# A change to a kernel

A Trainium2 kernel in Tile. Each change is traced through the code before it is run; then its result is given, and at the end why.

## The inputs

From the reference program:

~~~python
kernel_name = 'mk_conv_preact_d4_conv_nhwc16_321fe6'
~~~

The reference program's inputs, by name, type and shape:

~~~text
x: float32 [1024, 16, 16, 16]
L0_conv_core0: float32 [1, 16, 16, 16]
L0_conv_core1: float32 [16, 16, 16, 16]
L0_conv_core2: float32 [16, 16, 16, 1]
L1_conv_conv1_w: float32 [16, 1, 3, 3]
L1_conv_conv1_b: float32 [16]
L1_conv_conv2_w: float32 [16, 1, 3, 3]
L1_conv_conv2_b: float32 [16]
L1_conv_fc0_w: float32 [128, 48]
L1_conv_fc0_b: float32 [128]
L1_conv_fc1_w: float32 [16, 128]
L1_conv_fc1_b: float32 [16]
L2_conv_filters: float32 [3, 3, 16, 16]
L2_conv_bias: float32 [16]
L3_conv_conv1_w: float32 [16, 1, 3, 3]
L3_conv_conv1_b: float32 [16]
L3_conv_conv2_w: float32 [16, 1, 3, 3]
L3_conv_conv2_b: float32 [16]
L3_conv_fc0_w: float32 [128, 48]
L3_conv_fc0_b: float32 [128]
L3_conv_fc1_w: float32 [16, 128]
L3_conv_fc1_b: float32 [16]
~~~

## The kernel

This version passes the check below. Parts that the changes do not touch are left out, as marked.

~~~python
from collections import defaultdict
from contextlib import ExitStack
import concourse.bass as bass
import concourse.tile as tile
from concourse import mybir
from concourse._compat import with_exitstack
from concourse.masks import make_identity
F32 = mybir.dt.float32
BF16 = mybir.dt.bfloat16
AF = mybir.ActivationFunctionType
ALU = mybir.AluOpType
AX = mybir.AxisListType
ENG = mybir.EngineType
ORDERED = {ENG.PE, ENG.DVE, ENG.Activation, ENG.Pool, ENG.SP}
PSUM = bass.MemoryType.PSUM
B, S, C = 1024, 16, 16
P = 128
NB = 512
NCH = B // NB
NL = 32
HID = 128
GN_EPS = 1e-5
ALIVE = 0.1
TERMS = [
# ... lines 25 to 34 left out
XPATS = [(0, 1), (2, None), (None, 0), (1, 2)]
# ... lines 36 to 50 left out
TRIPLES = [
# ... lines 52 to 56 left out
NSLOT = 24
def triple(wo):
    k, w = divmod(3 * wo, S)
    if w >= S - 2:
        n = 2 if w == S - 1 else 3
        return n, 12 + 3 * n
    return w % 2, 6 * k + 3 * (w % 2)
def channel(q, k, g):
    return 12 * q + 3 * ((k - g) % 4) + k
@with_exitstack
def conv_preact_kernel(ctx: ExitStack, tc: tile.TileContext, a: dict, out: bass.AP):
    nc = tc.nc
    V, A, G, T = nc.vector, nc.scalar, nc.gpsimd, nc.tensor
    ctx.enter_context(tc.manual_schedule(engines=ORDERED))
    const = ctx.enter_context(tc.tile_pool(name="const", bufs=1))
    big = ctx.enter_context(tc.tile_pool(name="big", bufs=1))
    dram = ctx.enter_context(tc.tile_pool(name="dram", bufs=1, space=bass.MemoryType.DRAM))
    XN = [big.tile([P, NL, NB], F32, tag=f"xn{i}", name=f"xn{i}") for i in range(2)]
    xf = [
        [dram.tile([8, 4, P, NB], F32, tag=f"xf{l}_{n}", name=f"xf{l}_{n}") for n in range(NCH)]
        for l in range(5)
    ]
    xf[3] = xf[2]
    xr = [dram.tile([2, S, P, NB], F32, tag=f"xr{n}", name=f"xr{n}") for n in range(NCH)]
    pool = {}
    def stage(es, sb, ps):
        for key, sizes, kw in (("sb", sb, {}), ("ps", ps, {"space": PSUM})):
            p = es.enter_context(
                tc.tile_pool(name=f"{key}{len(pool)}", bufs=1, reuse_waits="tile", **kw)
            )
            pool[key] = p, sizes
        pool[len(pool)] = None
    def work(shape, tag, name, dt=F32):
        p, sizes = pool["sb"]
        return p.tile(shape, dt, tag=tag, name=name, bufs=sizes[tag])
    def bank(shape, tag, name):
        p, sizes = pool["ps"]
        return p.tile(shape, F32, tag=tag, name=name, bufs=sizes[tag])
    def psum(shape, name):
        return bank(shape, shared[0], name)
    flip, on_vector, shared = [0], [False], ["m"]
    def evac(dst, src):
        flip[0] ^= 1
        if flip[0] and not on_vector[0]:
            A.copy(dst, src)
        else:
            V.tensor_copy(dst, src)
    ident = const.tile([P, P], F32, tag="ident", name="ident")
    make_identity(nc, ident)
    def cst(name, shape, dt=F32):
        return const.tile(shape, dt, tag=name, name=name)
# ... lines 108 to 120 left out
        rows = slice(64 * hf, 64 * hf + 64)
# ... lines 122 to 155 left out
    def nca_weights(pre, room):
        L = {}
        fz = dram.tile([3, S + 2, HID], F32, tag=pre + "fz", name=pre + "fz")
        L["wy"] = wy = dram.tile([3, 4, 2, S, NSLOT, HID], F32, tag=pre + "wy", name=pre + "wy")
        L["pack"] = dram.tile([P, 833], F32, tag=pre + "pk", name=pre + "pk")
        flat = room.rearrange("p n b -> p (n b)")
        def tmp(rows, line, lo, n):
            return flat[0:rows, NB * line + lo : NB * line + lo + n]
        fc0n, fc1n = tmp(HID, 0, 0, 48), tmp(16, 0, 64, HID)
# ... lines 165 to 167 left out
        fs = tmp(96, 5, 0, S * HID)
# ... lines 169 to 205 left out
        def dense0():
            pt = psum([16, 3, HID], pre + "pt")
            for s in range(3):
                T.transpose(pt[:, s], fc0n[:, 16 * s : 16 * s + 16], ident)
            evac(fc0t, pt.rearrange("p s k -> p (s k)"))
            G.dma_start(
                fz[:, 1 : S + 1].rearrange("s h k -> h s k"), fc0t.rearrange("p (s k) -> p s k", s=3)
            )
            G.dma_start(fz[:, 0], zero[0:3])
            G.dma_start(fz[:, S + 1], zero[0:3])
        def bias_lines():
            pf = psum([48, 3 * HID], pre + "pf")
            T.matmul(pf, ones, fc0t, start=True, stop=True)
            V.tensor_scalar(fcb, pf, cb, None, ALU.mult)
        def bias_rows():
            pb = psum([HID, 256], pre + "pb")
            for s in range(3):
                T.matmul(
                    pb, fcb[:, HID * s : HID * s + HID], ind[:, s], start=s == 0, stop=s == 2
                )
            V.tensor_scalar(pk[:, 513:769], pb, b0, None, ALU.add)
        def dense1():
            pt = psum([P, 16], pre + "pt1")
            T.transpose(pt, fc1n, ident[0:16, 0:16])
            V.memset(pk[:, 769:833], 0.0)
            for par in range(2):
                evac(pk[:, 769 + 48 * par : 785 + 48 * par], pt)
        def xpats():
            xw = pk[:, 0:512].rearrange("p (n k) -> p n k", n=4)
            for n, pat in enumerate(XPATS):
                for v, s in enumerate(pat):
                    if s is not None:
                        G.dma_start(xw[16 * v : 16 * v + 16, n], fz[s, 1 : S + 1])
            for g in range(1, 4):
                G.dma_start(pk[32 * g : 32 * g + 32, 0:513], pk[0:32, 0:513])
            G.dma_start(L["pack"], pk)
        def taps():
            for n, terms in enumerate(TERMS):
                for s, kw in terms:
                    rows = slice(32 * s, 32 * s + 3)
                    V.tensor_copy(tk[rows, n], tc3[rows, :, kw])
            for s in range(3):
                for kh in range(3):
                    G.dma_start(
                        fs[32 * s + kh : 32 * s + kh + 1],
                        fz[s, 2 - kh : 18 - kh].rearrange("h k -> (h k)").unsqueeze(0),
                    )
# ... lines 253 to 272 left out
        def slots(n, i):
            return [6 * k + 3 * n + i for k in range(3)] if n < 2 else [12 + 3 * n + i]
        turn = [0]
        def fold(n):
            steps = []
            for f in range(2):
                uses = []
                for m, pats in enumerate(TRIPLES):
                    for i, pat in enumerate(pats):
                        over = m == 2 and i > 0 or m == 3 and i > 1
                        if over == bool(f):
                            for v in range(2):
                                if pat[v] == n:
                                    ks = range(3) if m < 2 else [m - 2]
                                    uses += zip(ks, slots(m, i), [v] * 3)
                if not uses:
                    continue
                e = fold_e[turn[0]]
                turn[0] ^= 1
                def half(a2, f=f, e=e):
                    pe = psum([P, NB], pre + "pe")
                    for hh in range(2):
                        h0 = NB * (2 * hh + a2)
                        T.matmul(
                            pe[64 * hh : 64 * hh + 36], tp[:, n, f], fs[:, h0 : h0 + NB],
                            start=True, stop=True,
                        )
                    for hh in range(2):
                        rows = slice(64 * hh, 64 * hh + 36)
                        evac(e[rows, NB * a2 : NB * a2 + NB], pe[rows])
                def send(e=e, uses=uses):
                    for k, s, v in uses:
                        for hh in range(2):
                            r0 = 64 * hh + 12 * k
                            G.dma_start(
                                wy.rearrange("q g v h s k -> v s (q g) h k")[
                                    v, s, :, 8 * hh : 8 * hh + 8
                                ],
                                e[r0 : r0 + 12].rearrange("p (h k) -> p h k", h=8),
                            )
                steps += [lambda half=half: half(0), lambda half=half: half(1), send]
            return steps
        steps = [inputs, dense0, bias_lines, bias_rows, dense1, taps, order, xpats]
        return L, steps + [x for n in range(len(TERMS)) for x in fold(n)]
    b2 = cst("b2", [P, 1])
    convw = cst("convw", [P, 448])
    def conv_weights():
        room = work([P, 2, NB], "t4", "convn").rearrange("p a b -> p (a b)")
        fn = room[:, 0:384].rearrange("p (y w o) -> p y w o", y=3, w=8)
        hn = room[:, 384:400]
        fw = convw[:, 0:384].rearrange("p (y w o v) -> p y w o v", y=3, w=4, v=2)
        hw = convw[:, 384:448].rearrange("p (e o v) -> p e o v", e=2, v=2)
        V.memset(room[:, 0:400], 0.0)
        V.memset(hw, 0.0)
        f = a["L2_conv_filters"]
        with nc.allow_non_contiguous_dma(reason="weights"):
            for w in range(8):
                for kw in range(3):
                    if 0 <= w + kw - 1 < 8:
                        wi = w + kw - 1
                        G.dma_start(
                            fn[32 * (wi // 2) + wi % 2 : 32 * (wi // 2) + 32 : 2, :, w],
                            f[:, kw].rearrange("y i o -> i y o"),
                        )
            for wh in range(2):
                for y in range(3):
                    r0 = 64 * wh + 16 * y
                    G.dma_start(hn[r0 : r0 + 16], f[y, 2 - 2 * wh])
            for m in range(4):
                for v in range(2):
                    G.dma_start(
                        b2[32 * m + v : 32 * m + 32 : 2], a["L2_conv_bias"].unsqueeze(1)
                    )
        def spread():
            for y in range(3):
                V.tensor_copy(fw[:, y], fn[:, y].rearrange("p (w v) o -> p w o v", v=2))
            for wh in range(2):
                rows = slice(64 * wh, 64 * wh + 64)
                for e in range(2):
                    V.tensor_copy(hw[rows, e, :, 1 - wh], hn[rows])
                V.memset(hw[64 * wh : 64 * wh + 16, 1], 0.0)
        return spread
    g_dram = dram.tile([2, 4, 2, 2 * S, S, P], F32, tag="g_dram", name="g_dram")
    c_dram = dram.tile([2, 16, 512], F32, tag="c_dram", name="c_dram")
    m_dram = dram.tile([16, P, 2, NB], F32, tag="m_dram", name="m_dram")
    PRODUCTS = [
        (4, (0, 0), {(1, 0): 1, (1, 1): -1}),
        (3, (1, 0), {(0, 0): 1, (1, 0): 1}),
        (5, (1, 1), {(0, 1): 1, (0, 0): -1}),
        (0, (0, 1), {(0, 1): 1, (1, 1): 1}),
        (6, 0, {(0, 0): 1, (1, 1): 1}),
        (2, 1, {(1, 1): 1}),
        (1, 2, {(0, 0): 1}),
    ]
    MIXED = [(4, 2, 3, 1), (5, 0, 1, 1), (6, 0, 3, 1), (2, 2, 0, -1), (1, 1, 3, -1)]
    def part_tile(p):
        flat = XN[p % 2].rearrange("p n b -> p (n b)")
        x = flat[:, 0:8192].rearrange("p (b t n i) -> p b t n i", b=2, t=4, n=2)
        e = flat[:, 8192:14336].rearrange("p (k t i) -> p k t i", k=3, t=4)
        return x, e
    mr = XN[0].rearrange("p n b -> p (n b)")[:, 14336:16384].rearrange("p (k n i) -> p k n i", k=2, n=2)
    def train_setup(room):
        c1t = room[0:16, 0:4096].rearrange("p (h i w a k) -> p h i w a k", h=2, i=S, w=4, a=2)
        ra = [room[0:16, 4096 + 512 * a2 : 4608 + 512 * a2].rearrange("p (s m b f) -> p s m b f", s=2, m=2, b=2) for a2 in range(2)]
        c0 = room[0:16, 5888:6144].rearrange("p (i o) -> p i o", o=S)
        c1n = work([P, 2, NB], "t4", "core1")[:, 0].rearrange("p (t f) -> p t f", t=2)
        r = work([P, NB], "n", "cores")
# ... lines 380 to 390 left out
        def cores():
            for h in range(2):
                for i2 in range(0, S, 4):
                    pt = bank([16, 4, P], "w", "pc1")
                    for j in range(4):
                        T.transpose(pt[:, j], c1n[:, h, 16 * (i2 + j) : 16 * (i2 + j) + 16], ident)
                    A.copy(c1t[:, h, i2 : i2 + 4].rearrange("p i w a k -> p i (w a k)"), pt)
            pt = bank([16, 2, P], "w", "pc0")
            for t in range(2):
                T.transpose(pt[:, t], c0n[:, t], ident)
# ... lines 401 to 405 left out
        def sums():
            c = c0.rearrange("p (b s t) o -> p s b (t o)", b=2, s=2)
            for a2 in range(2):
                G.memset(ra[a2], 0.0)
                G.tensor_copy(ra[a2][:, :, a2], c)
                G.dma_start(c_dram[a2], ra[a2].rearrange("p s m b f -> p (s m b f)"))
            st0["R"] = work([P, 2, 256], "R", "R")
            for g in range(4):
                G.dma_start(
                    st0["R"][32 * g : 32 * g + 32].rearrange("p s f -> p (s f)"),
                    c_dram.rearrange("a k f -> (a k) f"),
                )
        def gs(h, ih, o, ni, tag):
            if (h, ih, o) not in st0:
                if ih:
                    g = work([P, 2, NB], "t4", "g")
# ... lines 422 to 426 left out
            g, i2 = st0[h, ih, o]
            pg = bank([P, ni, 8, S], tag, "pg")
            for j in range(ni):
                T.matmul(
                    pg[:, j], c1t[:, h, 8 * ih + i2 + j].rearrange("p w a k -> p (w a k)"),
                    c2[:, P * o : P * o + P], start=True, stop=True,
                )
            A.copy(
                g[:, :, 16 * i2 : 16 * (i2 + ni)].rearrange("p o (j i) -> p j o i", j=ni), pg
            )
            st0[h, ih, o][1] += ni
            if i2 + ni == 8:
                nc.sync.dma_start(
                    g_dram[ih, 2 * h : 2 * h + 2, :, :, 8 * o : 8 * o + 8].rearrange(
                        "w v k o f -> (w v k) o f"
                    ),
                    g,
                )
        def all_gs(ih, tag):
            return [
                (1, lambda h=h, o=o: gs(h, ih, o, 4, tag)) for h in range(2) for o in range(2) for _ in range(2)
            ]
        return [cores, sums] + all_gs(0, "w"), all_gs(1, "m")
    def line_sum(parts, name, own, dear=False):
        st = {}
        def first():
            if own:
                st["t"] = parts[0]()
                return add(parts[1])()
            st["t"] = work([P, 2, NB], "t4", name)
            V.tensor_tensor(st["t"], parts[0](), parts[1](), ALU.add)
        def add(p):
            return lambda: V.tensor_tensor(st["t"], st["t"], p(), ALU.add)
        def last():
            st["s"] = work([P, NB], "s", name + "s")
            V.tensor_tensor(st["s"], st["t"][:, 0], st["t"][:, 1], ALU.add)
        x = 1.2 if dear else 0.0
        return st, [(1.2 + 2 * x, first)] + [(1.2 + x, add(p)) for p in parts[2:]] + [(0.8, last)]
    def squares(X, l0, n, on_act):
        def piece(l):
            def go():
                q = work([P, 2, NB], "t4", "sq")
                if on_act:
                    A.activation(q, X[:, l : l + 2], AF.Square)
                else:
                    V.tensor_tensor(q, X[:, l : l + 2], X[:, l : l + 2], ALU.mult)
                return q
            return go
        return [piece(l) for l in range(l0, l0 + n, 2)]
    def each(X, l0, n, m, op):
        def piece(l):
            def go():
                part = X[:, l : l + 2]
                V.tensor_tensor(part, part, m().unsqueeze(1).broadcast_to([P, 2, NB]), op)
            return (1.2, go)
        return [piece(l) for l in range(l0, l0 + n, 2)]
    def by_rows(steps):
        return [steps[8 * wh + h] for h in range(8) for wh in range(2)]
    def held(st, q=0):
        def copy():
            st["m", q] = work([P, NB], "s", "m")
            A.copy(st["m", q], st["p"])
        return (0, copy)
    def woven(steps, *more):
        out = []
        for i, step in enumerate(steps):
            out.append(step)
            out += [(0, x) if callable(x) else x for n, x in more if n == i + 1]
        return out
    def rstd(st, rows=slice(0, P)):
        def root():
            st["t"] = work([P, NB], "s", "t")
            A.activation(st["t"][rows], st["ve"][rows], AF.Sqrt)
        def newton():
            ve, t = st["ve"][rows], st["t"][rows]
            st["r"] = work([P, NB], "n", "r")
            r = st["r"][rows]
            V.reciprocal(r, t)
            V.tensor_tensor(t, r, r, ALU.mult)
            V.tensor_tensor(t, t, ve, ALU.mult)
            V.tensor_scalar(t, t, -0.5, 1.5, ALU.mult, ALU.add)
            V.tensor_tensor(r, r, t, ALU.mult)
        return [2, root, 3, (6, newton)]
    def norm_lines(X, on_act=True):
        parts = [lambda l=l: X[:, l : l + 2] for l in range(0, NL, 2)]
        s1, steps = line_sum(parts, "s1", False)
        s2, more = line_sum(squares(X, 0, NL, on_act), "s2", True, not on_act)
        st = {}
        def mean():
            st["p"] = psum([P, NB], "pmean")
            T.matmul(st["p"], gm_wc, s1["s"], start=True, stop=True)
        def var():
            st["v"] = psum([P, NB], "pvar")
            T.matmul(st["v"], gm_wc, s2["s"], start=True, stop=True)
        def keep():
            st["ve"] = work([P, NB], "n", "ve")
            V.tensor_scalar(st["ve"], st["v"], GN_EPS, None, ALU.add)
        steps = steps + [5, mean, 2, held(st), 2] + each(X, 0, NL, lambda: st["m", 0], ALU.subtract)
        steps += more + [5, var, 2, keep] + rstd(st)
        return steps + by_rows(each(X, 0, NL, lambda: st["r"], ALU.mult))
    def parts_cw(X, on_act):
        st = {}
        N = defaultdict(list)
        for q in range(4):
# ... lines 531 to 537 left out
            def mean_q(s1=s1):
                st["p"] = psum([P, NB], "pmean")
                T.matmul(st["p"], gm_cw, s1["s"], start=True, stop=True)
            def var_q(rows=rows, s2=s2):
                st["v"] = psum([P, NB], "pvar")
                T.matmul(
                    st["v"][rows], gv_cw.rearrange("p f j -> p (f j)"), s2["s"],
                    start=True, stop=True,
                )
            def keep_q(rows=rows):
                if "ve" not in st:
                    st["ve"] = work([P, NB], "n", "ve")
                V.tensor_scalar(st["ve"][rows], st["v"][rows], GN_EPS, None, ALU.add)
            def spread_q(rows=rows):
                st["p"] = psum([P, NB], "pr")
                T.matmul(st["p"], sel[rows], st["r"][rows], start=True, stop=True)
# ... lines 554 to 560 left out
    def alone(N, q):
        return (
            N["sums"][q] + [3, N["mean"][q], 1, N["held"][q], 1] + N["sq"][q]
            + [3, N["var"][q], 1, N["keep"][q]]
        )
    def norm_cw(X, on_act):
        st, N = parts_cw(X, on_act)
        sums, sq, hold = N["sums"], N["sq"], N["held"]
        mean, var, keep, spread = N["mean"], N["var"], N["keep"], N["spread"]
        steps = sums[0] + woven(sums[1], (2, mean[0]), (3, hold[0])) + [1] + sq[0]
        for q in (1, 2):
            steps += woven(
                sums[q + 1], (1, var[q - 1]), (3, keep[q - 1]), (3, mean[q]), (4, hold[q])
            ) + [2] + sq[q][:4]
            if q == 1:
                steps += sq[q][4:]
        steps += woven(sq[2][4:], (2, mean[3]), (3, hold[3]))
        steps += woven(sq[3], (2, var[2]), (4, keep[2])) + [5, var[3], 2, keep[3]]
        return steps + rstd(st) + [4] + scaled(N, range(4))
    def scaled(N, qs):
        steps = [N["spread"][qs[0]], 2, N["held"][qs[0]], 2]
        for q in qs:
            mul = N["mul"][q]
            if q < qs[-1]:
                mul = woven(mul, (2, N["spread"][q + 1]), (3, N["held"][q + 1]))
            steps += mul
        return steps
    def load_wc(X, src):
        return [
            lambda wh=wh, h=h: nc.sync.dma_start(X[:, 16 * wh + h : 16 * wh + h + 2], rows_wc(src, wh, h, 2))
            for wh in range(2)
            for h in range(0, S, 2)
        ]
    def load_cw(X, src):
        return [
            lambda q=q, w=w: nc.sync.dma_start(
                X[:, 8 * q + w : 8 * q + w + 2], src[w : w + 2, q].rearrange("w p b -> p w b")
            )
            for q in range(4)
            for w in range(0, 8, 2)
        ]
    def tile_cw(t, i):
        return t[i % 8, i // 8]
    def rows_wc(t, wh, h, n=1):
        t = t[4 * wh : 4 * wh + 4].rearrange("w q (c h) b -> (w q c) h b", h=S)
        return t[:, h : h + n]
    def rows_in(t, w):
        return t[w // 2].rearrange("q (c v h) b -> v (q c) h b", v=2, h=S)[w % 2]
    def input_steps(n, tag, lag, queue):
        st = {}
        slots = XN[1].rearrange("p n b -> p (n b)").rearrange("p (s f) -> p s f", s=8)
        X, E = part_tile(0)
        def load(half, bg):
            b0 = n * NB + bg * P
            queue.dma_start(
                slots[:, 4 * half + bg],
                a["x"][b0 : b0 + P, 8 * half : 8 * half + 8].rearrange("b h w c -> b (h w c)"),
            )
        def stats(half, bg):
            if half == 0 and bg == 0:
                st["b"] = work([P, NB], "s", "bn")[:, 0:384].rearrange(
                    "p (g k f e) -> p g k f e", g=4, k=8, f=2
                )
            x = slots[:, 4 * half + bg].rearrange("p (q g i) -> p q g i", g=8, i=2)
            for g in range(8):
                V.bn_stats(st["b"][:, bg, g, half], x[:, :, g])
# ... lines 627 to 646 left out
        def small():
            t = work([P, NB], "n", "small")
            st["mv"] = t[:, 0:64].rearrange("p (g k e) -> p g k e", g=4, k=8)
            st["ve"], st["t"], st["r"] = (
                t[:, 64 + 32 * j : 96 + 32 * j].rearrange("p (g k) -> p g k", g=4) for j in range(3)
            )
            for bg in range(4):
                for g in range(8):
                    V.bn_aggr(st["mv"][:, bg, g], st["b"][:, bg, g])
            V.tensor_scalar(st["ve"], st["mv"][:, :, :, 1], GN_EPS, None, ALU.add)
            A.activation(st["t"], st["ve"], AF.Sqrt)
        def newton():
            ve, t, r = st["ve"], st["t"], st["r"]
            V.reciprocal(r, t)
            V.tensor_tensor(t, r, r, ALU.mult)
            V.tensor_tensor(t, t, ve, ALU.mult)
            V.tensor_scalar(t, t, -0.5, 1.5, ALU.mult, ALU.add)
            V.tensor_tensor(r, r, t, ALU.mult)
        def widen(k):
            st["e", k] = e = work([P, NB], "s", "wide").rearrange("p (g f) -> p g f", g=4)
            src = st["mv"][:, :, :, 0] if k == 0 else st["r"]
            for bg in range(4):
                V.tensor_copy(
                    e[:, bg].rearrange("p (w g i) -> p w g i", w=8, i=2),
                    src[:, bg].unsqueeze(1).unsqueeze(3).broadcast_to([P, 8, 8, 2]),
                )
        def spread(k):
            pt = bank([P, 4, P], tag[0], "ptmr")
            for bg in range(4):
                T.transpose(pt[:, bg], st["e", k][:, bg], ident)
            A.copy(mr[:, k, n], pt.rearrange("p g b -> p (g b)"))
# ... lines 678 to 686 left out
    def normed(p, n, src=None):
        X, E = part_tile(p)
        def op(b, t, k):
            x = X[:, b, t : t + 2, n]
            y = x if k or src is None else X[:, b, t : t + 2, src]
            m = mr[:, k, n].unsqueeze(1).broadcast_to([P, 2, NB])
            V.tensor_tensor(x, y, m, ALU.mult if k else ALU.subtract)
        return [(1.2, lambda b=b, t=t, k=k: op(b, t, k)) for b in range(2) for t in (0, 2) for k in range(2)]
    def combined(p, first):
        X, E = part_tile(p)
        def op(t, k):
            h = slice(t, t + 2)
            x = {(b, n): X[:, b, h, n] for b in range(2) for n in range(2)}
            e = [E[:, j, h] for j in range(3)]
            out, y, z, f = [
                (x[1, 0], x[1, 0], x[0, 0], ALU.subtract),
                (e[0], x[0, 0], x[1, 1], ALU.add),
                (e[2], x[1, 0], e[0], ALU.add),
                (e[1], x[0, 0], x[0, 1], ALU.add),
                (x[0, 1], x[0, 1], x[1, 1], ALU.subtract),
            ][k]
            V.tensor_tensor(out, y, z, f)
# ... lines 709 to 711 left out
    def load_part(p):
        X, E = part_tile(p)
        return [
            lambda n=n, b=b: nc.sync.dma_start(
                X[:, b, :, n],
                xr[n][p // 2, 8 * b + 4 * (p % 2) : 8 * b + 4 * (p % 2) + 4].rearrange("h p b -> p h b"),
            )
            for n in range(2)
            for b in range(2)
        ]
    def part_steps(p):
        steps = load_part(p) + [10] + normed(p, 0) + normed(p, 1)
        return steps + combined(p, True) + combined(p, False)
    def output_steps(n):
        steps = []
        def load(h, st):
            st["x"] = work([P, 2, NB], "xs", "xs")
            st["o"] = work([P, 4, 2, P], "xo", "xo")
            for w in range(S):
                nc.sync.dma_start(
                    st["x"][16 * (w % 8) : 16 * (w % 8) + 16, w // 8], rows_in(xf[4][n], w)[:, h]
                )
        def turn(bg, st):
            pt = psum([P, 2, P], "ptout")
            for wh in range(2):
                T.transpose(pt[:, wh], st["x"][:, wh, bg * P : bg * P + P], ident)
            evac(st["o"][:, bg], pt)
        def store(h, st):
            nc.sync.dma_start(
                out[n * NB : n * NB + NB, h].rearrange("(g b) w c -> b g (w c)", g=4),
                st["o"].rearrange("p g w c -> p g (w c)"),
            )
# ... lines 744 to 753 left out
    def layer_train():
        st = st0
        phases = [(0, 0, 2), (0, 2, 7), (1, 0, 7), (2, 0, 7), (3, 0, 7)]
        units = [(ph, q, w) for ph in range(5) for q in range(4) for w in range(4)]
        def gload(u):
            if u >= len(units):
                return
            ph, q, w = units[u]
            st["g", u] = work([P, 2, P], "gq", "gq")
            for r in range(4):
                nc.sync.dma_start(
                    st["g", u][32 * r : 32 * r + 32],
                    g_dram[phases[ph][0] // 2, w, :, :, 4 * q + r].rearrange("v k f -> k v f"),
                )
# ... lines 768 to 786 left out
        def mix(u, i):
            if u >= len(units):
                return
            k, x, y, sign = MIXED[i]
            m0, m1 = phases[units[u][0]][1:]
            if k in [x[0] for x in PRODUCTS[m0:m1]]:
                w = st["w", u]
                V.tensor_tensor(w[:, k], w[:, x], w[:, y], ALU.add if sign > 0 else ALU.subtract)
        def tiles(t, q, w):
            return t[w : w + 5 : 4, q].rearrange("w p b -> p w b")
        def place(u, n):
            ph, q, w = units[u]
            if ph == 4 and n == 0:
                return XN[0][:, 8 * q + w : 8 * q + w + 5 : 4]
            return st["r", u][:, :, n]
        def fetch(u):
            if u >= len(units):
                return
            ph, q, w = units[u]
            st["r", u] = work([P, 2, 2, NB], "r", "r0")
            if ph == 1:
                for (a2, n), j in (((1, 1), 0), ((0, 0), 1)):
                    nc.sync.dma_start(st["r", u][:, a2, n], m_dram[4 * q + w, :, j])
            for n in range(2) if ph > 1 else ():
                nc.sync.dma_start(place(u, n), tiles(xf[1][n], q, w))
        def residual(u):
            ph, q, w = units[u]
            x = st["x"] = work([P, 2, NB], "t4", "res0")
            for c in range(4):
                for v in range(2):
                    r0 = 32 * c + 16 * v
                    l0 = 16 * (2 * w + v) + 4 * q + c
                    nc.sync.dma_start(
                        x[r0 : r0 + 16], xr[ph - 2][:, :, l0].rearrange("a h b -> h a b")
                    )
        def store(u):
            ph, q, w = units[u]
            if ph == 0:
                nc.sync.dma_start(m_dram[4 * q + w], st["r", u][:, 0])
                return
            for n in range(2):
                nc.sync.dma_start(tiles(xf[1][n], q, w), place(u, n))
        def pieces(u, k):
# ... lines 830 to 834 left out
            def go(t0):
                X, E = part_tile(p)
                if t0 == 0:
                    st["po"] = bank([P, NB], "o", "po0")
                po, at = st["po"], 2 * k + t0 // 2
                for t in range(t0, t0 + 2):
                    x = E[:, what, t] if isinstance(what, int) else X[:, what[0], t, what[1]]
                    T.matmul(po, st["w", u][:, matrix, t], x, start=t == 0, stop=t == 3)
                if at == 0:
                    build(u + 1)
                if at == 1 and u > 0:
                    store(u - 1)
                if at == mid:
                    gload(u + 2)
                for i in range(5):
                    if at == min(5 + i, 2 * mid - 1):
                        mix(u + 1, i)
                if at == (late or mid):
                    fetch(u + 1)
                if at == 3 and ph in (2, 3):
                    residual(u)
                if t0 == 2:
                    gather(u, k, po, goes)
                if u == len(units) - 1 and at == 2 * mid - 1:
                    store(u)
            return [lambda: go(0), lambda: go(2)]
        def gather(u, k, po, goes):
            ph = units[u][0]
            if ph == 0:
                A.copy(st["r", u][:, 0, k], po)
                return
            r = {(a2, n): place(u, n)[:, a2] for a2 in range(2) for n in range(2)}
            if ph == 1 and k == 0:
                V.tensor_tensor(r[1, 0], r[1, 1], r[0, 0], ALU.add)
            for at, sign in goes.items():
                if ph == 1 and at == (0, 1) and k == 0:
                    A.copy(r[at], po)
                elif ph == 1 and at == (1, 1) and k == 1:
                    V.tensor_tensor(r[at], po, r[at], ALU.subtract)
                else:
                    V.tensor_tensor(r[at], r[at], po, ALU.add if sign > 0 else ALU.subtract)
            if k == 4 and ph in (2, 3):
                V.tensor_tensor(place(u, ph - 2), place(u, ph - 2), st["x"], ALU.add)
        def start():
            gload(0)
            gload(1)
            build(0)
            for i in range(5):
                mix(0, i)
            fetch(0)
        steps = []
        for i in range(5):
            p, m0, m1 = phases[i]
            steps.append([x for u in range(16 * i, 16 * i + 16) for k in range(m1 - m0) for x in pieces(u, k)])
        return start, steps
    conv = dict(
        fw=convw[:, 0:384].rearrange("p (y m) -> p y m", y=3),
        hw=convw[:, 384:448].rearrange("p (e m) -> p e m", e=2),
    )
    def layer_conv(X, n):
        st = {}
        def start():
            halo(0, A)
        def halo(k, queue=nc.sync):
            t = st["h", k] = work([P, 4, NB], "hx", "hx")
            for wh in range(2):
                src = X[slice(97, 128, 2) if wh else slice(0, 32, 2), 16 * (1 - wh) : 16 * (1 - wh) + 16]
                for y in range(3):
                    r0, h0 = 64 * wh + 16 * y, 4 * k + y - 1
                    lo, hi = max(h0, 0), min(h0 + 4, S)
                    queue.dma_start(t[r0 : r0 + 16, lo - h0 : hi - h0], src[:, lo:hi])
                    if lo > h0:
                        queue.dma_start(t[r0 : r0 + 16, 0:1], src[:, 0:1])
        def inner(h, y):
            for wh in range(2):
                T.matmul(
                    st["po", h][wh], conv["fw"][:, y], X[:, 16 * wh + h + y - 1],
                    start=y == max(0, 1 - h), stop=y == min(2, S - h),
                )
        def across(h):
            rows = 32 if h == S - 1 else 48
            for wh in range(2):
                cols = slice(0, 32) if wh else slice(96, 128)
                T.matmul(
                    st["po", h][wh][cols], conv["hw"][64 * wh : 64 * wh + rows, h == 0],
                    st["h", h // 4][64 * wh : 64 * wh + rows, h % 4], start=False, stop=False,
                )
        def first(h):
            if h % 2 == 0 and h > 0:
                finish(h - 1)
            if h % 4 == 1 and h + 4 < S:
                halo(h // 4 + 1)
            st["po", h] = [bank([P, NB], "o", "po2") for _ in range(2)]
            inner(h, max(0, 1 - h))
        def last(h):
            inner(h, min(2, S - h))
            if h % 2 == 0 or h == S - 1:
                finish(h)
        waiting = []
        def finish(h):
            for wh in range(2):
                r = work([P, NB], "r", "conv")
                A.activation(r, st["po", h][wh], AF.Identity, bias=b2)
                waiting.append((rows_wc(xf[2][n], wh, h), r.unsqueeze(1)))
            while waiting and 2 * h + 2 - len(waiting) < 4 * (h - 4):
                G.dma_start(*waiting.pop(0), accum_op=ALU.add)
        steps = []
        for h in range(0, S, 2):
            for j in (h, h + 1):
                steps.append(lambda j=j: first(j))
                if 0 < j < S - 1:
                    steps.append(lambda j=j: inner(j, 1))
            steps += [
                lambda h=h: (across(h), across(h + 1)), lambda h=h: last(h), lambda h=h: last(h + 1)
            ]
        return start, steps
    def layer_nca(X, n, l, L, xo=None):
        st = {}
        quads = [(q, w2, v) for q in range(4) for w2 in range(8) for v in range(2)]
        AHEAD, FAR = 2, 3
        BANKS, SKEW = 6, (0, 1, 2, 1)
        def rows_of(q, w2, v):
            return [16 * (4 * q + j) + 2 * w2 + v for j in range(4)]
        def weights(m):
            if m >= len(quads):
                return
            q, w2, v = quads[m]
            slot = triple(2 * w2 + v)[1]
            if q > 0:
                st["wq", m] = work([P, 3, HID], "wq", "wq")
                nc.sync.dma_start(
                    st["wq", m],
                    L["wy"][q - 1].rearrange("g v h s k -> (g v h) s k")[:, slot : slot + 3],
                )
        def lines(m):
            if m >= len(quads) or triple(2 * quads[m][1] + quads[m][2])[0] < 2:
                return
            nx = st["nx", m] = work([P, 2, NB], "nx", "nx")
            for r in rows_of(*quads[m]):
                tiles = row_tiles(r)
                g = tiles[0][0] % 4
                over = [t[0] % C for t in tiles if t[0] % 4 != g]
                c, n1 = over[0], len(over)
                nc.sync.dma_start(
                    nx[32 * g : 32 * g + 32, 0:n1],
                    X[32 * (c % 4) : 32 * (c % 4) + 32, 8 * (c // 4) : 8 * (c // 4) + n1],
                )
        def fetch(i):
            r = st["r", *divmod(i, 8)] = work([P, NB], "r", "res1")
            nc.sync.dma_start(r, tile_cw(xf[l][n], i))
        def start():
            st["m"] = work([P, 8, NB], "mask", "mask", BF16)
            for m in range(AHEAD):
                weights(m)
            for m in range(FAR):
                lines(m)
        def fc1(q, w2, v, hid):
            if v == 0:
                st["po"] = bank([P, NB], "o", "po1")
                if q > 0:
                    fetch(8 * q + w2)
            po = st["po"]
            for j in range(4):
                T.matmul(
                    po[32 * j : 32 * j + 32], nca["w1"][:, v], hid[j], start=v == 0, stop=v == 1
                )
            if v == 1:
                finish(q, w2, po)
        def finish(q, w2, po):
            if q == 0:
                V.tensor_scalar(
                    st["f", w2][64:96], po[96:128], nca["b1"][96:128], ALIVE, ALU.add, ALU.is_gt
                )
            u = st["u", q, w2] = work([P, NB], "u", "u")
            V.scalar_tensor_tensor(u, po, nca["b1"], X[:, 8 * q + w2], ALU.add, ALU.add)
            if q > 0:
                residual(q, w2)
                return
            ws = range(w2 - 1 if w2 else 0, 8 if w2 == 7 else w2)
            def masked():
                for w in ws:
                    mask(w)
                    residual(0, w)
            for w in ws:
                fetch(w)
            after(3, masked)
        def flags(w2):
            f = st["f", w2] = work([P, NB], "f", "flags", BF16)
            V.tensor_scalar(f[96:128], X[96:128, w2], ALIVE, None, ALU.is_gt)
# ... lines 1024 to 1037 left out
        def residual(q, w2):
            u, r = st["u", q, w2], st["r", q, w2]
            G.tensor_tensor(u, u, st["m"][:, w2], ALU.mult)
            G.tensor_tensor(r, r, u, ALU.add)
            if xo is None:
                after(7, lambda: nc.sync.dma_start(tile_cw(xf[l + 1][n], 8 * q + w2), r))
            else:
                after(8, lambda: turn(q, w2, r))
        def turn(q, w2, r):
            pt = psum([P, 4, 4, 2, S], "ptx")
            for bg in range(4):
                T.transpose(
                    pt[:, bg].rearrange("p c v h -> p (c v h)"), r[:, bg * P : bg * P + P], ident
                )
            for v in range(2):
                evac(
                    xo[:, :, :, 2 * w2 + v, 4 * q : 4 * q + 4].rearrange("p g h c -> p g c h"),
                    pt[:, :, :, v],
                )
        later = []
        def after(n, fn):
            later.append((st["slot"] + n, fn))
        def plan():
# ... lines 1061 to 1066 left out
            while f < len(quads):
# ... lines 1068 to 1086 left out
                t, begun = t + 1, begun + 1
        def step(slot):
            def go():
                t = st["slot"]
                if isinstance(slot, int):
                    q, w2, v = quads[slot]
                    fc1(q, w2, v, [st["hid", slot, j] for j in range(4)])
                else:
                    for x in slot:
                        tile_of_row(*x)
                due = [fn for n, fn in later if n <= t]
                later[:] = [x for x in later if x[0] > t]
                for fn in due:
                    fn()
                st["slot"] = t + 1
            return go
# ... lines 1103 to 1127 left out
        def rest():
            while later:
                step([])()
        st["slot"] = 0
        return start, [step(slot) for slot in plan()] + [rest]
    def run(layer, us, loads, *spans, by=0.0):
        start, main = layer
        start()
        loads, done = list(loads), 0
        todo = []
        for bg, lo, hi in spans:
            bg = [b if isinstance(b, tuple) else (1, b) if callable(b) else (b, None) for b in bg]
            idle = sum(b[0] for b in bg if b[1] is None) / (us * (hi - lo))
            less = min(1.0, 0.7 / idle) if idle else 1.0
            weight = sum(b[0] for b in bg if b[1] is not None)
            at = lo
            for cost, step in bg:
                if step is None:
                    at += cost * less / us
                else:
                    todo.append((at, step))
                    at += (hi - lo) * (1 - idle * less) * cost / weight
        todo.sort(key=lambda x: x[0])
        for i, step in enumerate(main):
            step()
            part = (i + 1) / len(main)
            while done < len(loads) and done < len(loads) * part / (by or 1e-9):
                loads[done]()
                done += 1
            while todo and (todo[0][0] < part or i == len(main) - 1):
                todo.pop(0)[1]()
    def put(L):
        return lambda: nc.sync.dma_start(pack, L["pack"])
    X0, X1 = XN
    gn = dict(t4=3, s=3, n=2)
    def steps_of(*more):
        return (lambda: None), [x for m in more for x in m]
    def now(steps):
        for step in steps:
            step = step[1] if isinstance(step, tuple) else step
            if callable(step):
                step()
    def beside(xs, ys):
        pause = [12, 8, 1, 1, 6, 6, 4, 4] + [1] * (len(xs) - 8)
        return [z for x, y, t in zip(xs, ys, pause) for z in (x, 2.6, y, 2.6, t)]
    L1, make1 = nca_weights("L1_conv_", X1[:, 0:16])
    L3, make3 = nca_weights("L3_conv_", X1[:, 16:32])
    with ExitStack() as es:
# ... lines 1176 to 1186 left out
        start()
        now(normed(0, 0, 1) + combined(0, True))
        tag[0] = "m"
        late = lines[0][10:] + lines[1][4:]
        loads, stat, lines, tail = input_steps(1, tag, 2, G)
        woven_in = [x for j in range(2) for i in range(4) for x in stat[j][i : i + 1] + lines[j][4 * i : 4 * i + 4]]
        run(
            steps_of(phases[0]), 130, (),
            (late[:6] + loads[0:4] + late[6:] + loads[4:] + later + woven_in + tail + normed(0, 1) + combined(0, False), 0.0, 1.0),
        )
        run(
            steps_of(phases[1]), 350, (),
            (beside(make1, make3), 0.0, 0.74), (part_steps(1), 0.75, 0.98),
        )
        for i in (2, 3):
            run(
                steps_of(phases[i]), 415, (), (part_steps(i), 0.05, 0.9),
                ([lambda: conv.update(s=conv_weights()), 60, lambda: conv["s"]()] if i == 2 else [0.0], 0.0, 0.5),
            )
        nst, N = parts_cw(X0, True)
        for q in range(4):
            bg = alone(N, q - 1) if q else [0.0]
            if q == 3:
                bg = bg + rstd(nst, slice(0, 96)) + [3] + scaled(N, range(3))
            run(
                steps_of(phases[4][56 * q : 56 * q + 56]), 104, [put(L1)] if q == 3 else (),
                (bg, 0.08, 0.95),
            )
    nst.clear()
    last = alone(N, 3) + rstd(nst, slice(96, 128)) + [3] + scaled(N, [3])
    nca_sb = dict(t4=2, s=3, n=2, wq=5, mask=1, f=5, hid=8, u=2, r=4, nx=1)
    nca_ps = dict(h=6, o=2)
    conv_sb, conv_ps = dict(gn, s=3, r=12, hx=3), dict(o=6, m=2)
    on_vector[0] = True
    with ExitStack() as es:
        shared[0] = "o"
        stage(es, nca_sb, nca_ps)
        run(
            layer_nca(X0, 0, 1, L1), 250, load_cw(X1, xf[1][1]), (last, 0.0, 0.18),
            (norm_cw(X1, False), 0.21, 1.0), by=0.3,
        )
        run(
            layer_nca(X1, 1, 1, L1), 245, load_wc(X0, xf[2][0]), (norm_lines(X0, False), 0.2, 1.0), by=0.3
        )
    with ExitStack() as es:
        shared[0] = "m"
        stage(es, conv_sb, conv_ps)
        run(layer_conv(X0, 0), 108, load_wc(X1, xf[2][1]), (norm_lines(X1), 0.09, 1.08), by=0.07)
        run(
            layer_conv(X1, 1), 108, load_cw(X0, xf[3][0]) + [put(L3)], (norm_cw(X0, True), 0.09, 1.1), by=0.07
        )
    with ExitStack() as es:
        shared[0] = "o"
        stage(es, nca_sb, nca_ps)
        run(layer_nca(X0, 0, 3, L3), 245, load_cw(X1, xf[3][1]), (norm_cw(X1, False), 0.2, 1.0), by=0.3)
    with ExitStack() as es:
        stage(es, dict(nca_sb, xs=2, xo=2), nca_ps)
        xo = X0.rearrange("p n b -> p (n b)").rearrange("p (g h w c) -> p g h w c", g=4, h=S, w=S)
        run(layer_nca(X1, 1, 3, L3, xo), 280, (), (output_steps(0), 0.0, 1.0))
        for h in range(0, S, 8):
            for g in range(4):
                b0 = NB + g * P
                nc.sync.dma_start(
                    out[b0 : b0 + P, h : h + 8].rearrange("b h w c -> b (h w c)"),
                    xo[:, g, h : h + 8].rearrange("p h w c -> p (h w c)"),
                )
_INS = ["x", "L0_conv_core0", "L0_conv_core1", "L0_conv_core2"]
for _l in ("L1_conv_", "L3_conv_"):
    _INS += [_l + n for n in ("conv1_w", "conv1_b", "conv2_w", "conv2_b", "fc0_w", "fc0_b", "fc1_w", "fc1_b")]
_INS += ["L2_conv_filters", "L2_conv_bias"]
def kernel(**inputs):
    import numpy as _np
    import concourse.bacc as _bacc
    from concourse.bass_utils import run_bass_kernel_spmd as _run
    nc = _bacc.Bacc("TRN2", target_bir_lowering=False, num_devices=1)
    arrays, args = {}, {}
    for name in _INS:
        v = _np.ascontiguousarray(inputs[name])
        arrays[f"in_{name}_dram"] = v
        args[name] = nc.dram_tensor(
            f"in_{name}_dram", v.shape, mybir.dt.from_np(v.dtype), kind="ExternalInput"
        ).ap()
    out = nc.dram_tensor("out_0_dram", (B, S, S, C), F32, kind="ExternalOutput").ap()
# ... lines 1270 to 1274 left out
~~~

## The check

Each version is built for the chip and then run in the instruction-level simulator with its race detector on. The run must end, and the outputs must be finite and agree with the reference within bounds. A version can fail by a data race, a semaphore race, a deadlock, NaN or inf, wrong values, a read of memory that it has not written, or a refusal by the build. The simulator fills memory that was never written with NaN and refuses most reads of bytes that still belong to an earlier tile. Tile gives a tile its slot at its first write; tiles of one tag take their slots in the order in which the code first writes them, while other ready work may be reordered; a deadlock over slots is found when the kernel is built. The race detector takes semaphore waits and drains, with what follows from them, as order. Queue order serves between TensorE's matmuls and transposes, except in the row-tile case below; on another engine it does not order a compute instruction's write after an earlier compute instruction's read, whatever the distance. It also counts as data races, when nothing orders them, two engines on one PSUM bank and 32-partition quadrant, reads included; two matmuls from different row tiles of one tiling mode into one bank and quadrant; and two Pool instructions in which different Q7 cores both read or both write the same 16 partitions, the cores being counted from each operand's start partition. A wait on an engine's compute instruction covers its earlier compute instructions. Most reads of SBUF or PSUM bytes last written under another tensor's name are refused, padding included.

## Change 1, to the kernel above

~~~diff
--- before.py
+++ after.py
@@ -315,14 +315,14 @@
         steps = [inputs, dense0, bias_lines, bias_rows, dense1, taps, order, xpats]
         return L, steps + [x for n in range(len(TERMS)) for x in fold(n)]
     b2 = cst("b2", [P, 1])
-    convw = cst("convw", [P, 448])
+    convw = cst("convw", [P, 512])
     def conv_weights():
         room = work([P, 2, NB], "t4", "convn").rearrange("p a b -> p (a b)")
         fn = room[:, 0:384].rearrange("p (y w o) -> p y w o", y=3, w=8)
-        hn = room[:, 384:400]
+        hn = room[:, 384:448].rearrange("p (n e o) -> p n e o", n=2, e=2)
         fw = convw[:, 0:384].rearrange("p (y w o v) -> p y w o v", y=3, w=4, v=2)
-        hw = convw[:, 384:448].rearrange("p (e o v) -> p e o v", e=2, v=2)
-        V.memset(room[:, 0:400], 0.0)
+        hw = convw[:, 384:512].rearrange("p (n e o v) -> p n e o v", n=2, e=2, v=2)
+        V.memset(room[:, 0:448], 0.0)
         V.memset(hw, 0.0)
         f = a["L2_conv_filters"]
         with nc.allow_non_contiguous_dma(reason="weights"):
@@ -336,8 +336,9 @@
                         )
             for wh in range(2):
                 for y in range(3):
-                    r0 = 64 * wh + 16 * y
-                    G.dma_start(hn[r0 : r0 + 16], f[y, 2 - 2 * wh])
+                    for e in range(2):
+                        r0 = 32 * (y + e)
+                        G.dma_start(hn[r0 + wh : r0 + 32 : 2, wh, e], f[y, 2 - 2 * wh])
             for m in range(4):
                 for v in range(2):
                     G.dma_start(
@@ -347,10 +348,7 @@
             for y in range(3):
                 V.tensor_copy(fw[:, y], fn[:, y].rearrange("p (w v) o -> p w o v", v=2))
             for wh in range(2):
-                rows = slice(64 * wh, 64 * wh + 64)
-                for e in range(2):
-                    V.tensor_copy(hw[rows, e, :, 1 - wh], hn[rows])
-                V.memset(hw[64 * wh : 64 * wh + 16, 1], 0.0)
+                V.tensor_copy(hw[:, wh, :, :, 1 - wh], hn[:, wh])
         return spread
     g_dram = dram.tile([2, 4, 2, 2 * S, S, P], F32, tag="g_dram", name="g_dram")
     c_dram = dram.tile([2, 16, 512], F32, tag="c_dram", name="c_dram")
@@ -451,17 +449,24 @@
         st = {}
         def first():
             if own:
-                st["t"] = parts[0]()
-                return add(parts[1])()
+                st["t"], st["q"] = parts[0](), parts[1]()
+                return add(1)()
             st["t"] = work([P, 2, NB], "t4", name)
             V.tensor_tensor(st["t"], parts[0](), parts[1](), ALU.add)
-        def add(p):
-            return lambda: V.tensor_tensor(st["t"], st["t"], p(), ALU.add)
+        def add(i):
+            def go():
+                x = st["q"] if own else parts[i]()
+                if own and not dear and i + 1 < len(parts):
+                    st["q"] = parts[i + 1]()
+                V.tensor_tensor(st["t"], st["t"], x, ALU.add)
+                if own and dear and i + 1 < len(parts):
+                    st["q"] = parts[i + 1]()
+            return go
         def last():
             st["s"] = work([P, NB], "s", name + "s")
             V.tensor_tensor(st["s"], st["t"][:, 0], st["t"][:, 1], ALU.add)
         x = 1.2 if dear else 0.0
-        return st, [(1.2 + 2 * x, first)] + [(1.2 + x, add(p)) for p in parts[2:]] + [(0.8, last)]
+        return st, [(1.2 + 2 * x, first)] + [(1.2 + x, add(i)) for i in range(2, len(parts))] + [(0.8, last)]
     def squares(X, l0, n, on_act):
         def piece(l):
             def go():
@@ -889,22 +894,31 @@
         return start, steps
     conv = dict(
         fw=convw[:, 0:384].rearrange("p (y m) -> p y m", y=3),
-        hw=convw[:, 384:448].rearrange("p (e m) -> p e m", e=2),
+        hw=convw[:, 384:512].rearrange("p (n e m) -> p n e m", n=2, e=2),
     )
     def layer_conv(X, n):
         st = {}
+        pending = []
         def start():
-            halo(0, A)
-        def halo(k, queue=nc.sync):
-            t = st["h", k] = work([P, 4, NB], "hx", "hx")
-            for wh in range(2):
-                src = X[slice(97, 128, 2) if wh else slice(0, 32, 2), 16 * (1 - wh) : 16 * (1 - wh) + 16]
-                for y in range(3):
-                    r0, h0 = 64 * wh + 16 * y, 4 * k + y - 1
-                    lo, hi = max(h0, 0), min(h0 + 4, S)
-                    queue.dma_start(t[r0 : r0 + 16, lo - h0 : hi - h0], src[:, lo:hi])
-                    if lo > h0:
-                        queue.dma_start(t[r0 : r0 + 16, 0:1], src[:, 0:1])
+            for copy in halo(0):
+                copy()
+        def halo(k):
+            steps = []
+            def begin():
+                st["h", k] = work([P, 2, 2, NB], "hx", "hx")
+                if k == 0:
+                    G.memset(st["h", k][0:32, :, 0], 0.0)
+            def copy(b, wh):
+                ls = [l for l in (4 * k - 1 + b, 4 * k + 1 + b) if 0 <= l < S]
+                at = (ls[0] - (4 * k - 1 + b)) // 2
+                l0 = 16 * (1 - wh) + ls[0]
+                A.copy(
+                    st["h", k][32 * b : 32 * b + 32, wh, at : at + len(ls)],
+                    X[96 * wh : 96 * wh + 32, l0 : l0 + 2 * len(ls) - 1 : 2],
+                )
+            def piece(b, wh):
+                return lambda: ((b, wh) == (0, 0) and begin(), copy(b, wh))
+            return [piece(b, wh) for b in range(4) for wh in range(2)]
         def inner(h, y):
             for wh in range(2):
                 T.matmul(
@@ -912,24 +926,36 @@
                     start=y == max(0, 1 - h), stop=y == min(2, S - h),
                 )
         def across(h):
-            rows = 32 if h == S - 1 else 48
+            rows = slice(0, 96 if h == S - 1 else P)
             for wh in range(2):
                 cols = slice(0, 32) if wh else slice(96, 128)
                 T.matmul(
-                    st["po", h][wh][cols], conv["hw"][64 * wh : 64 * wh + rows, h == 0],
-                    st["h", h // 4][64 * wh : 64 * wh + rows, h % 4], start=False, stop=False,
+                    st["po", h][wh][cols], conv["hw"][rows, wh, h % 2],
+                    st["h", h // 4][rows, wh, h // 2 % 2], start=False, stop=False,
                 )
         def first(h):
+            if h % 4 == 0 and h + 4 < S:
+                pending.extend(halo(h // 4 + 1))
+            st["po", h] = [bank([P, NB], "o", "po2") for _ in range(2)]
+            inner(h, max(0, 1 - h))
+            if h % 2 == 0 and h > 0:
+                finish(h - 2)
+        def middle(h):
+            inner(h, 1)
             if h % 2 == 0 and h > 0:
                 finish(h - 1)
-            if h % 4 == 1 and h + 4 < S:
-                halo(h // 4 + 1)
-            st["po", h] = [bank([P, NB], "o", "po2") for _ in range(2)]
-            inner(h, max(0, 1 - h))
         def last(h):
             inner(h, min(2, S - h))
-            if h % 2 == 0 or h == S - 1:
+            if h == S - 1:
+                finish(h - 1)
                 finish(h)
+        def step(*fs):
+            def go():
+                for f in fs:
+                    f()
+                if pending:
+                    pending.pop(0)()
+            return go
         waiting = []
         def finish(h):
             for wh in range(2):
@@ -941,11 +967,12 @@
         steps = []
         for h in range(0, S, 2):
             for j in (h, h + 1):
-                steps.append(lambda j=j: first(j))
+                steps.append(step(lambda j=j: first(j)))
                 if 0 < j < S - 1:
-                    steps.append(lambda j=j: inner(j, 1))
+                    steps.append(step(lambda j=j: middle(j)))
             steps += [
-                lambda h=h: (across(h), across(h + 1)), lambda h=h: last(h), lambda h=h: last(h + 1)
+                step(lambda h=h: across(h), lambda h=h: across(h + 1)),
+                step(lambda h=h: last(h)), step(lambda h=h: last(h + 1)),
             ]
         return start, steps
     def layer_nca(X, n, l, L, xo=None):
@@ -1231,9 +1258,9 @@
     with ExitStack() as es:
         shared[0] = "m"
         stage(es, conv_sb, conv_ps)
-        run(layer_conv(X0, 0), 108, load_wc(X1, xf[2][1]), (norm_lines(X1), 0.09, 1.08), by=0.07)
+        run(layer_conv(X0, 0), 108, load_wc(X1, xf[2][1]), (norm_lines(X1), 0.09, 1.04), by=0.07)
         run(
-            layer_conv(X1, 1), 108, load_cw(X0, xf[3][0]) + [put(L3)], (norm_cw(X0, True), 0.09, 1.1), by=0.07
+            layer_conv(X1, 1), 108, load_cw(X0, xf[3][0]) + [put(L3)], (norm_cw(X0, True), 0.09, 1.06), by=0.07
         )
     with ExitStack() as es:
         shared[0] = "o"
~~~

### Trace

1. Hunks in order.
   - `convw` grows from 448 to 512 columns (+256 bytes per partition). `hn`/`hw` become `(n e o)` and `(n e o v)` views, and the memset covers 448 columns.
   - Head weights are loaded at `r0 = 32 * (y + e)`, at rows of parity `wh`.
   - `spread` copies `hn[:, wh]` into `hw[:, wh, :, :, 1 - wh]`.
   - `line_sum` holds a square in `st["q"]` one piece ahead (tag `t4`).
   - `conv["hw"]` is re-viewed.
   - `halo` turns from DMAs into ScalarE copies into an `hx` tile `[P, 2, 2, NB]`, with a GpSimd memset and a `pending` list.
   - `across` contracts over 96 or 128 rows.
   - `first`/`middle`/`last` move the `finish` calls (tag `o`, 6 banks), and `step` wraps each step.
   - The background spans end at 1.04 and 1.06.

2. Weight shapes. `room[:, 384:448]` is 64 = 2·2·16 columns, and `convw[:, 384:512]` is 128 = 2·2·16·2. For y=2, e=1, r0 is 96 and the slice ends at 128. Its 16 rows match the `[16,16]` block `f[y, 2 - 2 * wh]`. The widened `V.memset(room[:, 0:448], 0.0)` writes the gaps, and `V.memset(hw, 0.0)` writes the unused v. Both operands of the spread copy are `[P,2,16]`. Every byte of `hw` is therefore written.

3. Do the weights match the data parity? `rows_wc` puts pair w at partitions 32w, with v the low bit. For wh=0 the source is `X[0:32]` of lines 16 and up, and its even rows are the near column; the weights sit at `r0 + 0 :: 2`. For wh=1 the source is `X[96:128]` and the weights sit on odd rows. This agrees with the old `slice(0, 32, 2)` and `slice(97, 128, 2)`. Output v is `1 - wh` as before.

4. Line mapping. Block b, index j of halo k holds line 4k-1+b+2j. Output h = 4k+2j+e with tap y needs line h+y-1, so b = y+e. That is where the weights are. h=5: k=1, j=0, e=1, lines 4, 5, 6 at b=1, 2, 3. The mapping is right.

5. Which parts of each halo tile are written?
   - k=0, b=0: candidate lines -1 and 1, so `ls=[1]`, `at=1`; index 0 is covered by `G.memset(st["h", k][0:32, :, 0], 0.0)`.
   - k=1: b=0 gives 3, 5; b=3 gives 6, 8; full.
   - k=3: b=0 gives 11, 13; b=1 gives 12, 14; b=2 gives 13, 15; b=3 gives 14 and 16. Line 16 fails `0 <= l < S`, so `ls=[14]`, `at=0`. Partitions 96..127 at index 1 are written by nothing, for either wh, because the memset runs only for `k == 0`.

6. Who reads index 1 of halo 3? `h // 2 % 2` is 0 for h=12, 13 and 1 for h=14, 15. For h=15, `rows = slice(0, 96 if h == S - 1 else P)` gives 0..96, which stays off the gap. For h=14, `h == S - 1` is false, so rows are 0..128 and the moving operand is `st["h", 3][0:128, wh, 1]`. That includes the unwritten 32 partitions × 512 columns.

7. Do zero weights save h=14? Its e is 0, and block 3 of e=0 has zero weights since y+e is at most 2. The matmul still streams those rows, and the read itself occurs. With `hx=3`, tiles 0, 1, 2 take the three slots and tile 3 takes a slot back from an earlier one, whose block 3, index 1 was written (line 4 for tile 0). The bytes still belong to that earlier tile, so the simulator refuses the read. Never-written bytes would be NaN and fail as well. The finding holds on every schedule, in the first `layer_conv`.

8. Is anything met earlier there? `pending`: `first(0)` queues 8 copies. Each step pops one, with 6 steps for rows 0, 1 and 7 for rows 2, 3, so all are emitted before `first(4)`. Halo 3, queued at `first(8)`, has 14 steps before `first(12)`. `across` never precedes its copies.

9. Banks: `first(2)` opens the fifth and sixth banks, then `finish(0)` is emitted; `middle(2)` emits `finish(1)`. `first(3)` needs row 0's banks and `first(4)` row 1's, both already covered. `last(15)` emits 14 and 15. All 16 rows finish once, in order. Each `finish` follows its row's `last`, so no partial sum is read. Tag `r` still peaks at 12 at h=5, the bufs given.

10. Legality: the ScalarE copies run between partition starts that are multiples of 32, within SBUF. The GpSimd memset is SBUF only. The `across` output stays at columns 0 or 96 of a bank with K of 96 or 128. Its operands start at partition 0, so the row tile is the same as for `inner`, which removes the row-64 start of the old wh=1 form. `hx` stays 8 KiB per slot.

11. `line_sum`: can the look-ahead jam `t4`? With ScalarE squares and `t4=2` (`last = alone(N, 3)` in the first nca stage), the sum and x hold both slots while ScalarE waits to write the next square. The VectorE add that frees x depends only on x and the sum, both already written, and sits on a different queue. It can go ahead and release the slot. For squares made on VectorE, `norm_lines` passes `not on_act` as `dear`, so the next square is written after the add. What `parts_cw` passes is in omitted lines and stays undecided.

12. Weighing: weights, mapping, banks and queueing close. The certain fault is `across(14)`, which reads partitions 96..127 of index 1 in halo tile 3, never written under that tile. The hidden `dear` argument of `parts_cw` is the only rival, and no printed line shows it wrong. The forecast is a refused read of memory that the tile never wrote.

Verdict before the run: it reads memory that it has not written, or goes out of bounds (chance of passing: 4 in 100).

### Result

The version read memory that it had not written, or went out of bounds.

~~~text
RuntimeError: Attempt to read data for sbuf tensor hx_12595 (id: 1231) accessed memory that's potentially conflicting with
  - hx_12396 (line 91, id: 1211)
~~~

## Trying a fix

Steps 5 to 7 found this fault: `hx_12595` is a halo tile with an unwritten block, and those bytes still belong to the earlier tile `hx_12396`. A repair must keep `across(14)` off block 3, which has only zero weights there; shortening its contraction needs no extra write.

~~~diff
--- before.py
+++ after.py
@@ -927,5 +927,5 @@
                 )
         def across(h):
-            rows = slice(0, 96 if h == S - 1 else P)
+            rows = slice(0, 96 if h >= S - 2 else P)
             for wh in range(2):
                 cols = slice(0, 32) if wh else slice(96, 128)
~~~

Rows 14 and 15 are the only readers of index 1 in halo 3, and both now stop at partition 96. Row 14 still gets lines 13, 14 and 15 from blocks 0 to 2, so no term is lost. No tile, slot or queue order changes. The remaining risk is a second fault after the first `across(14)`, such as wrong values in the new weights or a race in a later norm; the recounted mapping and slots make that unlikely. Chance of passing: 88 in 100.

The patched version passed the check.

The run confirms that shortening row 14's contraction ends the refused read, with no second fault behind it; the patched version was not run on a chip. The patch cures the fault: the unwritten bytes are no longer operands, and the change gives up nothing. "A repair must keep `across(14)` off block 3" is too strong, since writing zeros there would also give defined operands.

## Why change 1 failed

The deciding rule comes from the stated check: most reads of bytes that still belong to an earlier tile are refused, this matmul's included, and a zero weight does not turn the operand into one that is not read.

Before the change, each side contracted its own 48 rows, one block of 16 per tap, and `rows = 32 if h == S - 1 else 48` dropped the last block only for row 15. Row 14's third tap had its line 15 loaded, so the narrowing at `S - 1` was enough. The packed layout lets both row parities share four blocks, which brings row 14 onto a block that it does not use.

On a chip (not run), the stale bytes would be a finite copy of an earlier line (line 4 from tile 0) multiplied by zero weights, so the sum should not change. By the code, only the checker objects.

The trace in hindsight. The forecast was right, by the real cause. Steps 5, 6 and 7 decided it and hold: the gap, its reader and the reuse of the slot.

Recounted: 8 copies against 13 steps before `first(4)`, 14 steps from `first(8)` to `first(12)`, 12 `r` tiles at h=5, and 8 KiB per `hx` slot all agree.

Step 11 left the `dear` argument of `parts_cw` open because its lines are left out. A deadlock over slots is found when the kernel is built, and the failing version was built and reached the simulator's refusal, so that run already rules out such a jam. The patched version keeps the same look-ahead and passes, so it is no fault under this check.

To carry over. When a halo is repacked into partition blocks and fed to one wide matmul, list the blocks that the edge tiles leave unwritten and compare them with the row range of every output row that reads them. Zero weights do not remove the read.
